# A change to a kernel

A Trainium2 kernel in Tile. Each change is traced through the code before it is run; then its result is given, and at the end why.

## The kernel

This version passes the check below.

~~~python
from contextlib import ExitStack
import concourse.bass as bass
import concourse.tile as tile
from concourse import mybir
from concourse.masks import make_identity
from concourse._compat import with_exitstack
F32 = mybir.dt.float32
I32 = mybir.dt.int32
AF = mybir.ActivationFunctionType
ALU = mybir.AluOpType
AX = mybir.AxisListType
PSUM = bass.MemoryType.PSUM
DRAM = bass.MemoryType.DRAM
P = 128
D = 256
KC = D // P
GC = 4
GE = GC * P
EPS = 1e-5
NEG = -1.0e30
@with_exitstack
def tile_gps_layer(ctx: ExitStack, tc: tile.TileContext, a: dict, out: bass.AP):
    nc = tc.nc
    x = a["x"]
    N = x.shape[0]
    NT = -(-N // P)
    NP = NT * P
    LAST = N - (NT - 1) * P
    NG = a["dst"].shape[0]
    EDIM = a["ea"].shape[2] // GC
    HEADS, DIMS = 4, 64
    CW = D + HEADS
    WW = CW + EDIM + 1
    L = a["Wq"].shape[0]
    MH, DH = 8, 32
    FF = a["W1"].shape[2]
    FC = FF // P
    NE = a["W1p"].shape[0]
    BLK = 4
    blocks = [list(range(s, min(s + BLK, NT))) for s in range(0, NT, BLK)]
    def rows(t):
        return P if t < NT - 1 else LAST
    def row_bc(ap, n):
        return bass.AP(tensor=ap.tensor, offset=ap.offset, ap=[[0, P], [1, n]])
    const = ctx.enter_context(tc.tile_pool(name="const", bufs=1))
    stat = ctx.enter_context(tc.tile_pool(name="stat", bufs=2))
    dram = ctx.enter_context(tc.tile_pool(name="dram", bufs=1, space=DRAM))
    persist = ctx.enter_context(tc.tile_pool(name="persist", bufs=1))
    ident = const.tile([P, P], F32, name="ident")
    make_identity(nc, ident)
    eps_c = const.tile([P, 1], F32, name="eps_c")
    nc.gpsimd.memset(eps_c, EPS)
    ones_c = const.tile([P, 1], F32, name="ones_c")
    nc.gpsimd.memset(ones_c, 1.0)
    iota_n = const.tile([P, P], F32, name="iota_n")
    nc.gpsimd.iota(iota_n, pattern=[[1, P]], base=0, channel_multiplier=0,
                   allow_small_or_imprecise_dtypes=True)
    xm = persist.tile([P, NT, D], F32, name="xm")
    xl_d = dram.tile([NP, D], F32, name="xl_d")
    r_d = dram.tile([NP, D], F32, name="r_d")
    def ln_stats(src, mv_t):
        st = stat.tile([P, nc.vector.BN_STATS_DIM], F32, name="bnst", bufs=4)
        nc.vector.bn_stats(st, src)
        nc.vector.bn_aggr(mv_t, st)
    def ln_rstd(mv):
        rstd = stat.tile([P, NT], F32, name="rstd")
        nc.scalar.activation(rstd, mv[:, :, 1], AF.Sqrt, bias=eps_c)
        nc.vector.reciprocal(rstd, rstd)
        return rstd
    def normalize(dst, src, mv, rstd, t):
        nc.vector.tensor_scalar(dst, src, mv[:, t, 0:1], rstd[:, t:t + 1],
                                op0=ALU.subtract, op1=ALU.mult)
    with ExitStack() as g:
        gc = g.enter_context(tc.tile_pool(name="gc", bufs=1))
        gw = g.enter_context(tc.tile_pool(name="gw", bufs=2))
        wlr = gc.tile([P, KC, 2 * D], F32, name="wlr")
        nc.sync.dma_start(wlr, a["wlrT"].rearrange("(k p) o -> p k o", p=P))
        blr = gc.tile([P, 2 * D], F32, name="blr")
        nc.sync.dma_start(blr, row_bc(a["blr"], 2 * D))
        att = gc.tile([P, D], F32, name="att")
        nc.sync.dma_start(att, row_bc(a["att"], D))
        gbias = gc.tile([P, D], F32, name="gbias")
        nc.sync.dma_start(gbias, row_bc(a["gbias"], D))
        wez = gc.tile([GC * EDIM, GC, D], F32, name="wez")
        nc.gpsimd.memset(wez, 0.0)
        for c in range(GC):
            nc.sync.dma_start(wez[c * EDIM:(c + 1) * EDIM, c, :], a["weT"])
        GJ = a["dstg"].shape[1]
        GPP = a["dstg"].shape[0]
        dstg = gw.tile([GPP, GJ, GE], I32, name="dstg", bufs=1)
        nc.sync.dma_start(dstg, a["dstg"])
        dmin = gc.tile([GPP, GJ], F32, name="dmin")
        dmax = gc.tile([GPP, GJ], F32, name="dmax")
        nc.vector.tensor_reduce(dmin, dstg, axis=AX.X, op=ALU.min)
        nc.vector.tensor_reduce(dmax, dstg, axis=AX.X, op=ALU.max)
        t_lo = gc.tile([GPP, GJ, NT], F32, name="t_lo")
        nc.gpsimd.iota(t_lo, pattern=[[0, GJ], [P, NT]], base=0, channel_multiplier=0,
                       allow_small_or_imprecise_dtypes=True)
        t_hi = gc.tile([GPP, GJ, NT], F32, name="t_hi")
        nc.gpsimd.iota(t_hi, pattern=[[0, GJ], [P, NT]], base=P, channel_multiplier=0,
                       allow_small_or_imprecise_dtypes=True)
        g_up = gc.tile([GPP, GJ, NT], F32, name="g_up")
        nc.gpsimd.iota(g_up, pattern=[[1, GJ], [0, NT]], base=1, channel_multiplier=GJ,
                       allow_small_or_imprecise_dtypes=True)
        g_dn = gc.tile([GPP, GJ, NT], F32, name="g_dn")
        nc.gpsimd.iota(g_dn, pattern=[[-1, GJ], [0, NT]], base=NG, channel_multiplier=-GJ,
                       allow_small_or_imprecise_dtypes=True)
        nc.vector.tensor_tensor(t_hi, t_hi, dmin[:, :, None].to_broadcast([GPP, GJ, NT]), op=ALU.is_gt)
        nc.vector.tensor_tensor(t_lo, t_lo, dmax[:, :, None].to_broadcast([GPP, GJ, NT]), op=ALU.is_le)
        nc.vector.tensor_mul(t_lo, t_lo, t_hi)
        span = gc.tile([GPP, 2, NT], F32, name="span")
        for k, gi in enumerate((g_up, g_dn)):
            nc.vector.tensor_mul(gi, gi, t_lo)
            nc.vector.tensor_reduce(span[:, k, :], gi.rearrange("p j t -> p t j"), axis=AX.X, op=ALU.max)
        rng_i = gc.tile([1, 2, NT], I32, name="rng_i")
        with tc.tile_pool(name="ps_rng", bufs=1, space=PSUM) as pr:
            sp_t = pr.tile([2 * NT, GPP], F32, name="sp_t")
            nc.tensor.transpose(sp_t, span.rearrange("p k t -> p (k t)"), ident[:GPP, :GPP])
            sp_m = gc.tile([2 * NT, 1], F32, name="sp_m")
            nc.vector.tensor_reduce(sp_m, sp_t, axis=AX.X, op=ALU.max)
            sp_r = pr.tile([1, 2 * NT], F32, name="sp_r")
            nc.tensor.transpose(sp_r, sp_m, ident[:2 * NT, :2 * NT])
            up_dn = gc.tile([1, 2, NT], F32, name="up_dn")
            nc.vector.tensor_copy(up_dn.rearrange("p k t -> p (k t)"), sp_r)
            rng = gc.tile([1, 2, NT], F32, name="rng")
            nc.vector.tensor_scalar(rng[:, 0, :], up_dn[:, 1, :], -1.0, float(NG), op0=ALU.mult, op1=ALU.add)
            nc.vector.tensor_sub(rng[:, 1, :], up_dn[:, 0, :], rng[:, 0, :])
            nc.vector.tensor_scalar_max(rng[:, 1, :], rng[:, 1, :], 0.0)
            nc.vector.tensor_scalar_min(rng[:, 0, :], rng[:, 0, :], float(NG - 1))
            nc.vector.tensor_copy(rng_i, rng)
        mv0 = stat.tile([P, NT, 2], F32, name="mv")
        if LAST < P:
            nc.gpsimd.memset(xm[:, NT - 1, :], 0.0)
        for t in range(NT):
            nc.sync.dma_start(xm[:rows(t), t, :], x[t * P:t * P + rows(t), :])
            ln_stats(xm[:, t, :], mv0[:, t, :])
        rstd0 = ln_rstd(mv0)
        xl = gc.tile([P, NT, D], F32, name="xl")
        xr = gc.tile([P, NT, D], F32, name="xr")
        with tc.tile_pool(name="ps_pr", bufs=2, space=PSUM) as pp:
            for t in range(NT):
                normalize(xm[:, t, :], xm[:, t, :], mv0, rstd0, t)
                pt = pp.tile([P, KC, P], F32, name="pt")
                for k in range(KC):
                    nc.tensor.transpose(pt[:, k, :], xm[:, t, k * P:(k + 1) * P], ident)
                xt = gw.tile([P, KC, P], F32, name="xt", bufs=3)
                nc.scalar.copy(xt, pt)
                pj = pp.tile([P, 2 * D], F32, name="pj")
                for k in range(KC):
                    nc.tensor.matmul(pj, lhsT=xt[:, k, :], rhs=wlr[:, k, :],
                                     start=(k == 0), stop=(k == KC - 1))
                nc.vector.tensor_add(xl[:, t, :], pj[:, :D], blr[:, :D])
                nc.vector.tensor_add(xr[:, t, :], pj[:, D:], blr[:, D:])
                nc.sync.dma_start(xl_d[t * P:(t + 1) * P, :], xl[:, t, :])
        ps_s = g.enter_context(tc.tile_pool(name="ps_s", bufs=1, space=PSUM))
        ps_a = g.enter_context(tc.tile_pool(name="ps_a", bufs=2, space=PSUM))
        ps_o = g.enter_context(tc.tile_pool(name="ps_o", bufs=1, space=PSUM))
        ps_e = g.enter_context(tc.tile_pool(name="ps_e", bufs=1, space=PSUM))
        ps_m = g.enter_context(tc.tile_pool(name="ps_m", bufs=1, space=PSUM))
        ps_c = g.enter_context(tc.tile_pool(name="ps_c", bufs=1, space=PSUM))
        def node_tile(t):
            l1, (base,) = nc.values_load_multi_w_load_instructions(
                rng_i[0:1, 0, t:t + 1], min_val=0, max_val=NG - 1, bass_reorder=False)
            l2, (count,) = nc.values_load_multi_w_load_instructions(
                rng_i[0:1, 1, t:t + 1], min_val=0, max_val=NG, bass_reorder=False)
            for ld in (*l1, *l2):
                tc.chain_iter_dep("node_tile", getattr(ld, "ins", ld))
            m_run = gw.tile([P, HEADS], F32, name="m_run")
            acc = gw.tile([P, D + HEADS], F32, name="acc")
            lsum = gw.tile([P, EDIM + 1], F32, name="lsum")
            nc.vector.memset(m_run, NEG)
            nc.vector.memset(acc, 0.0)
            nc.vector.memset(lsum, 0.0)
            def load(pipe, iv):
                gi = nc.s_assert_within(
                    base + iv, 0, NG - 1,
                    skip_runtime_bounds_check_because="base + count <= NG and iv < count")
                si = pipe.intermediate_tile([P, GC], I32)
                di = pipe.intermediate_tile([P, GC], I32)
                ea = pipe.intermediate_tile([P, GC * EDIM], F32)
                xg = pipe.intermediate_tile([P, GC, D], F32)
                nc.sync.dma_start(si, a["src"][bass.ds(gi, 1)].rearrange("g p c -> (g p) c"))
                nc.sync.dma_start(di, a["dst"][bass.ds(gi, 1)].rearrange("g p c -> (g p) c"))
                nc.sync.dma_start(ea, a["ea"][bass.ds(gi, 1)].rearrange("g p c -> (g p) c"))
                for c in range(GC):
                    nc.gpsimd.indirect_dma_start(
                        out=xg[:, c, :], out_offset=None, in_=xl_d[:, :],
                        in_offset=bass.IndirectOffsetOnAxis(ap=si[:, c:c + 1], axis=0))
                return di, ea, xg
            def score(pipe, iv, tiles):
                di, ea, xg = tiles
                oh = pipe.intermediate_tile([P, GC, P], F32)
                oht = pipe.intermediate_tile([P, GC, P], F32)
                pen = pipe.intermediate_tile([P, GC, P], F32)
                al = pipe.intermediate_tile([P, GC, HEADS], F32)
                dl = gw.tile([P, GC], F32, name="dl")
                nc.vector.tensor_scalar_add(dl, di, -float(t * P))
                for c in range(GC):
                    nc.vector.tensor_scalar(oh[:, c, :], iota_n, dl[:, c:c + 1], None, op0=ALU.is_equal)
                po = ps_o.tile([P, GC, P], F32, name="po")
                for c in range(GC):
                    nc.tensor.transpose(po[:, c, :], oh[:, c, :], ident)
                nc.scalar.copy(oht, po)
                nc.scalar.activation(pen, po, AF.Copy, bias=NEG, scale=-NEG)
                pe = ps_e.tile([GC * EDIM, P], F32, name="pe", tag="pe")
                nc.tensor.transpose(pe, ea, ident)
                eat = gw.tile([GC * EDIM, P], F32, name="eat")
                nc.scalar.copy(eat, pe)
                ps = ps_s.tile([P, GC, D], F32, name="ps")
                for c in range(GC):
                    nc.tensor.matmul(ps[:, c, :], lhsT=eat, rhs=wez[:, c, :], start=True, stop=False)
                    nc.tensor.matmul(ps[:, c, :], lhsT=oht[:, c, :], rhs=xr[:, t, :], start=False, stop=True)
                s = gw.tile([P, GC, D], F32, name="s")
                nc.vector.tensor_add(s, ps, xg)
                nc.vector.scalar_tensor_tensor(s, s, 0.2, s, op0=ALU.mult, op1=ALU.max)
                nc.gpsimd.tensor_mul(s, s, att[:, None, :].to_broadcast([P, GC, D]))
                nc.vector.tensor_reduce(al, s.rearrange("p c (h d) -> p c h d", h=HEADS), axis=AX.X, op=ALU.add)
                xk = pipe.intermediate_tile([P, GC, D], F32)
                nc.scalar.copy(xk, xg)
                w = pipe.intermediate_tile([P, GC, WW], F32)
                nc.gpsimd.tensor_copy(w[:, :, CW:WW - 1], ea.rearrange("p (c k) -> p c k", c=GC))
                nc.gpsimd.memset(w[:, :, WW - 1:], 1.0)
                return w, xk, oh, oht, pen, al
            def merge(pipe, iv, tiles):
                w, xg, oh, oht, pen, al = tiles
                gm = gw.tile([P, HEADS], F32, name="gm")
                for h in range(HEADS):
                    pa = ps_a.tile([P, GC, P], F32, name="pa")
                    for c in range(GC):
                        nc.tensor.transpose(pa[:, c, :], al[:, c, h:h + 1].to_broadcast([P, P]), ident)
                    scr = gw.tile([P, GC, P], F32, name="scr")
                    nc.vector.tensor_tensor_reduce(
                        scr, pa, pen, scale=1.0, scalar=NEG, op0=ALU.add, op1=ALU.max,
                        accum_out=gm[:, h:h + 1])
                m_new = gw.tile([P, HEADS], F32, name="m_new")
                nc.vector.tensor_max(m_new, m_run, gm)
                sc = gw.tile([P, HEADS], F32, name="sc")
                nc.vector.tensor_sub(sc, m_run, m_new)
                nc.scalar.activation(sc, sc, AF.Exp)
                nc.vector.tensor_copy(m_run, m_new)
                pm = ps_m.tile([P, GC, HEADS], F32, name="pm", tag="pm")
                for c in range(GC):
                    nc.tensor.matmul(pm[:, c, :], lhsT=oht[:, c, :], rhs=m_new, start=True, stop=True)
                ex = w[:, :, D:CW]
                d = gw.tile([P, GC, HEADS], F32, name="d")
                nc.vector.tensor_sub(d, al, pm)
                nc.vector.tensor_scalar_min(d, d, 0.0)
                nc.scalar.activation(ex, d, AF.Exp)
                nc.gpsimd.tensor_mul(
                    w[:, :, :D].rearrange("p c (h d) -> p c h d", h=HEADS),
                    xg.rearrange("p c (h d) -> p c h d", h=HEADS),
                    ex[:, :, :, None].to_broadcast([P, GC, HEADS, DIMS]))
                pc = ps_c.tile([P, WW], F32, name="pc")
                for c in range(GC):
                    nc.tensor.matmul(pc, lhsT=oh[:, c, :], rhs=w[:, c, :], start=(c == 0), stop=(c == GC - 1))
                nc.vector.tensor_mul(acc[:, :D].rearrange("p (h d) -> p h d", h=HEADS),
                                     acc[:, :D].rearrange("p (h d) -> p h d", h=HEADS),
                                     sc[:, :, None].to_broadcast([P, HEADS, DIMS]))
                nc.vector.tensor_mul(acc[:, D:], acc[:, D:], sc)
                nc.vector.tensor_add(acc, acc, pc[:, :CW])
                nc.vector.tensor_add(lsum, lsum, pc[:, CW:])
            tc.For_i_pipelined([load, score, merge], 0, count, pool=gw, unroll=4, name=f"edges{t}")
            xo = gw.tile([P, D], F32, name="xo")
            if rows(t) < P:
                nc.gpsimd.memset(xo, 0.0)
            nc.sync.dma_start(xo[:rows(t)], x[t * P:t * P + rows(t), :])
            dg = gw.tile([P, 1], F32, name="dg")
            after = nc.vector.tensor_scalar_max(dg, lsum[:, EDIM:], 1.0)
            tc.chain_iter_dep("node_tile", after.ins)
            nc.vector.reciprocal(dg, dg)
            nc.vector.tensor_scalar(lsum[:, :EDIM], lsum[:, :EDIM], dg, None, op0=ALU.mult)
            pe = ps_e.tile([EDIM, P], F32, name="pes", tag="pe")
            nc.tensor.transpose(pe, lsum[:, :EDIM], ident)
            lat = gw.tile([EDIM, P], F32, name="lat")
            nc.scalar.copy(lat, pe)
            pc = ps_c.tile([P, D], F32, name="pcs", tag="pc")
            nc.tensor.matmul(pc, lhsT=lat, rhs=wez[:EDIM, 0, :], start=True, stop=True)
            s = gw.tile([P, D], F32, name="ss", tag="s")
            nc.vector.tensor_add(s, xl[:, t, :], xr[:, t, :])
            nc.vector.tensor_add(s, s, pc)
            nc.vector.scalar_tensor_tensor(s, s, 0.2, s, op0=ALU.mult, op1=ALU.max)
            nc.vector.tensor_mul(s, s, att)
            al = gw.tile([P, HEADS], F32, name="als")
            nc.vector.tensor_reduce(al, s.rearrange("p (h d) -> p h d", h=HEADS), axis=AX.X, op=ALU.add)
            m_new = gw.tile([P, HEADS], F32, name="mfs")
            nc.vector.tensor_max(m_new, m_run, al)
            e2 = gw.tile([P, 2, HEADS], F32, name="e2")
            nc.vector.tensor_sub(e2[:, 0, :], m_run, m_new)
            nc.vector.tensor_sub(e2[:, 1, :], al, m_new)
            nc.scalar.activation(e2, e2, AF.Exp)
            den = gw.tile([P, HEADS], F32, name="den")
            nc.vector.tensor_mul(den, acc[:, D:], e2[:, 0, :])
            nc.vector.tensor_add(den, den, e2[:, 1, :])
            nc.vector.tensor_scalar_add(den, den, 1e-16)
            nc.vector.reciprocal(den, den)
            nc.vector.tensor_mul(e2, e2, den[:, None, :].to_broadcast([P, 2, HEADS]))
            ob = gw.tile([P, D], F32, name="ob")
            def hd(v):
                return v.rearrange("p (h d) -> p h d", h=HEADS)
            nc.vector.tensor_mul(hd(ob), hd(acc[:, :D]), e2[:, 0, :, None].to_broadcast([P, HEADS, DIMS]))
            nc.vector.tensor_mul(hd(s), hd(xl[:, t, :]), e2[:, 1, :, None].to_broadcast([P, HEADS, DIMS]))
            nc.vector.tensor_add(ob, ob, s)
            nc.vector.tensor_add(ob, ob, gbias)
            nc.vector.tensor_scalar_max(s, ob, -85.0)
            nc.scalar.activation(s, s, AF.Exp, scale=-1.0)
            nc.vector.tensor_scalar_add(s, s, 1.0)
            nc.vector.reciprocal(s, s)
            nc.vector.tensor_mul(ob, ob, s)
            nc.vector.tensor_add(xo, xo, xm[:, t, :])
            nc.vector.tensor_add(xo, xo, ob)
            nc.sync.dma_start(r_d[t * P:(t + 1) * P, :], xo)
        for t in range(NT):
            node_tile(t)
    def evac_affine(k, dst, src, gcol, bcol):
        if k % 2 == 0:
            nc.scalar.activation(dst, src, AF.Identity, bias=bcol, scale=gcol)
        else:
            nc.vector.tensor_scalar(dst, src, gcol, bcol, op0=ALU.mult, op1=ALU.add)
    with ExitStack() as g:
        mw = g.enter_context(tc.tile_pool(name="mw", bufs=2))
        mc = g.enter_context(tc.tile_pool(name="mc", bufs=1))
        big = g.enter_context(tc.tile_pool(name="big", bufs=3))
        wk = g.enter_context(tc.tile_pool(name="wk", bufs=2))
        ps_a = g.enter_context(tc.tile_pool(name="ps_a2", bufs=4, space=PSUM))
        ps_t = g.enter_context(tc.tile_pool(name="ps_t2", bufs=2, space=PSUM))
        QS = DH ** -0.25
        def big_tile(shape, name):
            return big.tile(shape, F32, name=name, tag="big")
        bmask = mc.tile([P, P], F32, name="bmask")
        nc.gpsimd.memset(bmask, 0.0)
        for h in range(P // DH):
            nc.gpsimd.memset(bmask[h * DH:(h + 1) * DH, h * DH:(h + 1) * DH], 1.0)
        def transposed(blk, get, name, evac):
            pt = ps_t.tile([P, KC, BLK * P], F32, name="pt2")
            for i, t in enumerate(blk):
                src = get(i, t)
                for k in range(KC):
                    nc.tensor.transpose(pt[:, k, i * P:(i + 1) * P], src[:, k * P:(k + 1) * P], ident)
            for k in range(KC):
                evac(k, pt[:, k, :len(blk) * P])
        mv = stat.tile([P, NT, 2], F32, name="mv")
        for t in range(NT):
            ln_stats(xm[:, t, :], mv[:, t, :])
        for i in range(L):
            wqkv = mw.tile([P, KC, 3 * D], F32, name="wqkv")
            for j, nm in enumerate(("Wq", "Wk", "Wv")):
                nc.sync.dma_start(wqkv[:, :, j * D:(j + 1) * D], a[nm][i].rearrange("(k p) o -> p k o", p=P))
            wo = mw.tile([P, KC, D], F32, name="wo")
            nc.sync.dma_start(wo, a["Wo"][i].rearrange("(k p) o -> p k o", p=P))
            w1 = mw.tile([P, KC, FF], F32, name="w1")
            nc.sync.dma_start(w1, a["W1"][i].rearrange("(k p) f -> p k f", p=P))
            w2 = mw.tile([P, FC, D], F32, name="w2")
            nc.sync.dma_start(w2, a["W2"][i].rearrange("(f p) o -> p f o", p=P))
            vec = {}
            for nm, n in (("ln1_g", KC), ("ln1_b", KC), ("ln2_g", KC), ("ln2_b", KC), ("b1", FC)):
                vec[nm] = mw.tile([P, n], F32, name=nm)
                nc.sync.dma_start(vec[nm], a[nm][i])
            bo = mw.tile([P, D], F32, name="bo")
            nc.sync.dma_start(bo, row_bc(a["bo"][i], D))
            b2 = mw.tile([P, D], F32, name="b2")
            nc.sync.dma_start(b2, row_bc(a["b2"][i], D))
            def hidden_in(blk, mv, rstd, gn, bn, bias):
                ht = wk.tile([P, KC, BLK * P], F32, name="ht")
                def get(_, t):
                    xh = wk.tile([P, D], F32, name="xh", bufs=3)
                    normalize(xh, xm[:, t, :], mv, rstd, t)
                    nc.gpsimd.tensor_add(xm[:, t, :], xm[:, t, :], bias)
                    return xh
                transposed(blk, get, "ht", lambda k, p: evac_affine(
                    k, ht[:, k, :len(blk) * P], p, vec[gn][:, k:k + 1], vec[bn][:, k:k + 1]))
                return ht
            rstd = ln_rstd(mv)
            k_all = big_tile([P, NT, D], "k_all")
            v_all = big_tile([P, NT, D], "v_all")
            q_t = big_tile([P, KC, NP], "q_t")
            gm = wk.tile([P, D], F32, name="gmk")
            for blk in blocks:
                ht = hidden_in(blk, mv, rstd, "ln1_g", "ln1_b", bo)
                nb = len(blk)
                qs = wk.tile([P, BLK, MH, DH], F32, name="qs")
                qm = wk.tile([P, BLK, MH], F32, name="qm")
                for j, t in enumerate(blk):
                    pq = ps_a.tile([P, 2 * D], F32, name="pq", tag="a")
                    pv = ps_a.tile([P, D], F32, name="pv", tag="a")
                    for k in range(KC):
                        nc.tensor.matmul(pq, lhsT=ht[:, k, j * P:(j + 1) * P], rhs=wqkv[:, k, :2 * D],
                                         start=(k == 0), stop=(k == KC - 1))
                    for k in range(KC):
                        nc.tensor.matmul(pv, lhsT=ht[:, k, j * P:(j + 1) * P], rhs=wqkv[:, k, 2 * D:],
                                         start=(k == 0), stop=(k == KC - 1))
                    pqh = pq[:, :D].rearrange("p (h d) -> p h d", h=MH)
                    nc.vector.tensor_reduce(qm[:, j, :], pqh, axis=AX.X, op=ALU.max)
                    nc.vector.tensor_sub(qs[:, j], pqh, qm[:, j, :, None].to_broadcast([P, MH, DH]))
                    nc.scalar.copy(k_all[:, t, :], pq[:, D:])
                    nc.scalar.copy(v_all[:, t, :], pv)
                    if t == 0:
                        nc.gpsimd.tensor_copy(gm, k_all[:, t, :])
                    else:
                        r = rows(t)
                        nc.vector.tensor_max(gm[:r], gm[:r], k_all[:r, t, :])
                nc.scalar.activation(qs[:, :nb], qs[:, :nb], AF.Exp, scale=QS)
                qd = wk.tile([P, BLK, MH], F32, name="qd")
                nc.vector.tensor_reduce(qd[:, :nb], qs[:, :nb], axis=AX.X, op=ALU.add)
                nc.vector.reciprocal(qd[:, :nb], qd[:, :nb])
                for j in range(nb):
                    nc.gpsimd.tensor_mul(qs[:, j], qs[:, j], qd[:, j, :, None].to_broadcast([P, MH, DH]))
                c0 = blk[0] * P
                transposed(blk, lambda j, t: qs[:, j].rearrange("p h d -> p (h d)"), "qt",
                           lambda k, p: nc.scalar.copy(q_t[:, k, c0:c0 + nb * P], p))
            pg = ps_t.tile([P, KC, BLK * P], F32, name="pt2")
            cm = wk.tile([P, KC], F32, name="cm")
            for k in range(KC):
                nc.tensor.transpose(pg[:, k, :P], gm[:, k * P:(k + 1) * P], ident)
                nc.vector.tensor_reduce(cm[:, k:k + 1], pg[:, k, :P], axis=AX.X, op=ALU.max)
            kmb = wk.tile([P, D], F32, name="kmb")
            pb = ps_a.tile([P, D], F32, name="pb", tag="a")
            for k in range(KC):
                nc.tensor.transpose(pb[:, k * P:(k + 1) * P], cm[:, k:k + 1].to_broadcast([P, P]), ident)
            nc.vector.tensor_copy(kmb, pb)
            for n, blk in enumerate(blocks):
                ks = k_all[:, blk[0]:blk[-1] + 1, :]
                eng = nc.vector if n % 3 else nc.gpsimd
                eng.tensor_sub(ks, ks, kmb[:, None, :].to_broadcast([P, len(blk), D]))
                nc.scalar.activation(ks, ks, AF.Exp, scale=QS)
            pc = ps_a.tile([P, KC * P + KC], F32, name="pctx", tag="a")
            for j in range(KC):
                js = slice(j * P, (j + 1) * P)
                for t in range(NT):
                    r = rows(t)
                    nc.tensor.matmul(pc[:, js], lhsT=v_all[:r, t, js], rhs=k_all[:r, t, js],
                                     start=(t == 0), stop=(t == NT - 1))
                for t in range(NT):
                    r = rows(t)
                    nc.tensor.matmul(pc[:, KC * P + j:KC * P + j + 1], lhsT=k_all[:r, t, js], rhs=ones_c[:r],
                                     start=(t == 0), stop=(t == NT - 1))
            ct = wk.tile([P, KC, P], F32, name="ct")
            nc.vector.tensor_mul(ct, pc[:, :KC * P].rearrange("p (k d) -> p k d", k=KC),
                                 bmask[:, None, :].to_broadcast([P, KC, P]))
            kd = wk.tile([P, KC], F32, name="kd")
            nc.vector.reciprocal(kd, pc[:, KC * P:])
            cw = wk.tile([P, KC, D], F32, name="cw")
            for j in range(KC):
                pw = ps_a.tile([P, D], F32, name="pw", tag="a")
                nc.tensor.matmul(pw, lhsT=ct[:, j, :], rhs=wo[:, j, :], start=True, stop=True)
                nc.vector.tensor_scalar(cw[:, j, :], pw, kd[:, j:j + 1], None, op0=ALU.mult)
            mv = stat.tile([P, NT, 2], F32, name="mv")
            for t in range(NT):
                py = ps_a.tile([P, D], F32, name="py", tag="a")
                for k in range(KC):
                    nc.tensor.matmul(py, lhsT=q_t[:, k, t * P:(t + 1) * P], rhs=cw[:, k, :],
                                     start=(k == 0), stop=(k == KC - 1))
                nc.vector.tensor_add(xm[:, t, :], xm[:, t, :], py)
                ln_stats(xm[:, t, :], mv[:, t, :])
            rstd = ln_rstd(mv)
            mv2 = stat.tile([P, NT, 2], F32, name="mv")
            for blk in blocks:
                ht = hidden_in(blk, mv, rstd, "ln2_g", "ln2_b", b2)
                w = len(blk) * P
                hid = big_tile([P, FC, BLK * P], "hid")
                for f in range(FC):
                    ph = ps_a.tile([P, BLK * P], F32, name="ph", tag="a")
                    for k in range(KC):
                        nc.tensor.matmul(ph[:, :w], lhsT=w1[:, k, f * P:(f + 1) * P], rhs=ht[:, k, :w],
                                         start=(k == 0), stop=(k == KC - 1))
                    nc.scalar.activation(hid[:, f, :w], ph[:, :w], AF.Gelu, bias=vec["b1"][:, f:f + 1])
                for j, t in enumerate(blk):
                    py = ps_a.tile([P, D], F32, name="py", tag="a")
                    for f in range(FC):
                        nc.tensor.matmul(py, lhsT=hid[:, f, j * P:(j + 1) * P], rhs=w2[:, f, :],
                                         start=(f == 0), stop=(f == FC - 1))
                    nc.vector.tensor_add(xm[:, t, :], xm[:, t, :], py)
                    if i < L - 1:
                        ln_stats(xm[:, t, :], mv2[:, t, :])
            mv = mv2
        mv = stat.tile([P, NT, 2], F32, name="mv")
        for t in range(NT):
            rt = wk.tile([P, D], F32, name="rt", bufs=3)
            nc.sync.dma_start(rt, r_d[t * P:(t + 1) * P, :])
            nc.vector.tensor_add(xm[:, t, :], xm[:, t, :], rt)
            ln_stats(xm[:, t, :], mv[:, t, :])
    with ExitStack() as g:
        ec = g.enter_context(tc.tile_pool(name="ec", bufs=1))
        ew = g.enter_context(tc.tile_pool(name="ew", bufs=2))
        wk = g.enter_context(tc.tile_pool(name="wk3", bufs=2))
        ps_a = g.enter_context(tc.tile_pool(name="ps_a3", bufs=6, space=PSUM))
        ps_t = g.enter_context(tc.tile_pool(name="ps_t3", bufs=2, space=PSUM))
        def expert_weights(e):
            w1 = ew.tile([P, KC, FF], F32, name="ew1")
            w2 = ew.tile([P, FC, D], F32, name="ew2")
            b1 = ew.tile([P, FC], F32, name="eb1")
            s1, s2, sb = (a["W1s"], a["W2s"], a["b1s"]) if e == 0 else (
                a["W1p"][e - 1], a["W2p"][e - 1], a["b1p"][e - 1])
            nc.sync.dma_start(w1, s1.rearrange("(k p) f -> p k f", p=P))
            nc.sync.dma_start(w2, s2.rearrange("(f p) o -> p f o", p=P))
            nc.sync.dma_start(b1, sb)
            return w1, w2, b1
        wr = ec.tile([P, KC, NE], F32, name="wr")
        nc.sync.dma_start(wr, a["Wr"].rearrange("(k p) e -> p k e", p=P))
        b2s = ec.tile([P, D], F32, name="b2s")
        nc.sync.dma_start(b2s, row_bc(a["b2s"], D))
        b2p = ec.tile([NE, D], F32, name="b2p")
        nc.sync.dma_start(b2p, a["b2p"])
        order = ec.tile([P, NE], F32, name="order")
        nc.gpsimd.iota(order, pattern=[[-1, NE]], base=NE, channel_multiplier=0,
                       allow_small_or_imprecise_dtypes=True)
        xf_t = ec.tile([P, KC, NP], F32, name="xf_t")
        lg = ec.tile([P, NT, NE], F32, name="lg")
        rstd = ln_rstd(mv)
        for t in range(NT):
            xh = wk.tile([P, D], F32, name="xh3", bufs=3)
            normalize(xh, xm[:, t, :], mv, rstd, t)
            nc.gpsimd.tensor_add(xm[:, t, :], xm[:, t, :], b2s)
            pt = ps_t.tile([P, KC, P], F32, name="pt3")
            for k in range(KC):
                nc.tensor.transpose(pt[:, k, :], xh[:, k * P:(k + 1) * P], ident)
            nc.scalar.copy(xf_t[:, :, t * P:(t + 1) * P], pt)
            pr = ps_a.tile([P, NE], F32, name="pr", tag="a")
            for k in range(KC):
                nc.tensor.matmul(pr, lhsT=xf_t[:, k, t * P:(t + 1) * P], rhs=wr[:, k, :],
                                 start=(k == 0), stop=(k == KC - 1))
            nc.vector.tensor_copy(lg[:, t, :], pr)
        def bc(v):
            return v[:, :, None].to_broadcast([P, NT, NE])
        red = ec.tile([P, NT], F32, name="red")
        nc.vector.tensor_reduce(red, lg, axis=AX.X, op=ALU.max)
        nc.vector.tensor_sub(lg, lg, bc(red))
        nc.scalar.activation(lg, lg, AF.Exp)
        nc.vector.tensor_reduce(red, lg, axis=AX.X, op=ALU.add)
        nc.vector.reciprocal(red, red)
        nc.vector.tensor_mul(lg, lg, bc(red))
        top = ec.tile([P, 2, NT], F32, name="top")
        pick = ec.tile([P, 2, NT, NE], F32, name="pick")
        for n in range(2):
            nc.vector.tensor_reduce(top[:, n, :], lg, axis=AX.X, op=ALU.max)
            nc.vector.tensor_tensor(pick[:, n], lg, bc(top[:, n, :]), op=ALU.is_equal)
            nc.vector.tensor_mul(pick[:, n], pick[:, n], order[:, None, :].to_broadcast([P, NT, NE]))
            nc.vector.tensor_reduce(red, pick[:, n], axis=AX.X, op=ALU.max)
            nc.vector.tensor_tensor(pick[:, n], pick[:, n], bc(red), op=ALU.is_equal)
            if n == 0:
                nc.vector.scalar_tensor_tensor(lg, pick[:, n], -2.0, lg, op0=ALU.mult, op1=ALU.add)
        nc.vector.tensor_add(red, top[:, 0, :], top[:, 1, :])
        nc.vector.reciprocal(red, red)
        for n in range(2):
            nc.vector.tensor_mul(top[:, n, :], top[:, n, :], red)
            nc.vector.tensor_mul(pick[:, n], pick[:, n], bc(top[:, n, :]))
        mask = ec.tile([P, NT, NE], F32, name="mask")
        nc.vector.tensor_add(mask, pick[:, 0], pick[:, 1])
        for t in range(NT):
            pt = ps_t.tile([NE, P], F32, name="ptm", tag="pt3")
            nc.tensor.transpose(pt, mask[:, t, :], ident)
            mt = wk.tile([NE, P], F32, name="mt")
            nc.vector.tensor_copy(mt, pt)
            pb = ps_a.tile([P, D], F32, name="pbb", tag="a")
            nc.tensor.matmul(pb, lhsT=mt, rhs=b2p, start=True, stop=True)
            nc.vector.tensor_add(xm[:, t, :], xm[:, t, :], pb)
        for e in range(NE + 1):
            w1, w2, b1 = expert_weights(e)
            for blk in blocks:
                c0, w = blk[0] * P, len(blk) * P
                hid = wk.tile([P, FC, BLK * P], F32, name="hid3")
                for f in range(FC):
                    ph = ps_a.tile([P, BLK * P], F32, name="ph3", tag="a")
                    for k in range(KC):
                        nc.tensor.matmul(ph[:, :w], lhsT=w1[:, k, f * P:(f + 1) * P],
                                         rhs=xf_t[:, k, c0:c0 + w], start=(k == 0), stop=(k == KC - 1))
                    nc.scalar.activation(hid[:, f, :w], ph[:, :w], AF.Gelu, bias=b1[:, f:f + 1])
                for j, t in enumerate(blk):
                    py = ps_a.tile([P, D], F32, name="py3", tag="a")
                    for f in range(FC):
                        nc.tensor.matmul(py, lhsT=hid[:, f, j * P:(j + 1) * P], rhs=w2[:, f, :],
                                         start=(f == 0), stop=(f == FC - 1))
                    if e == 0:
                        nc.vector.tensor_add(xm[:, t, :], xm[:, t, :], py)
                    else:
                        nc.vector.scalar_tensor_tensor(xm[:, t, :], py, mask[:, t, e - 1:e], xm[:, t, :],
                                                       op0=ALU.mult, op1=ALU.add)
                    if e == NE:
                        r = rows(t)
                        nc.sync.dma_start(out[t * P:t * P + r, :], xm[:r, t, :])
_OUTS = [((3125, 256), "float32")]
def _layout(inp):
    import numpy as np
    def cols(v):
        v = np.asarray(v)
        lead = v.shape[:-1]
        v = v.reshape(lead + (v.shape[-1] // P, P))
        return np.ascontiguousarray(np.swapaxes(v, -1, -2))
    def padded(v, n, fill):
        v = np.asarray(v)
        rest = np.full((n - v.shape[0],) + v.shape[1:], fill, v.dtype)
        return np.concatenate([v, rest])
    n = inp["x"].shape[0]
    n_nodes = -(-n // P) * P
    e = inp["src"].shape[0]
    ng = -(-e // GE)
    ng += ng % 2
    src = padded(inp["src"], ng * GE, 0)
    dst = padded(inp["dst"], ng * GE, n_nodes)
    ea = padded(inp["edge_attr_16"], ng * GE, 0)
    o = {
        "x": inp["x"],
        "src": src.reshape(ng, P, GC),
        "dst": dst.reshape(ng, P, GC),
        "dstg": dst.reshape(-1, 2, GE),
        "ea": ea.reshape(ng, P, GC * ea.shape[1]),
        "wlrT": np.concatenate([np.asarray(inp["L0_gnn_W_l"]).T, np.asarray(inp["L0_gnn_W_r"]).T], 1),
        "blr": np.concatenate([np.asarray(inp["L0_gnn_b_l"]), np.asarray(inp["L0_gnn_b_r"])]),
        "weT": np.asarray(inp["L0_gnn_W_e"]).T,
        "att": np.asarray(inp["L0_gnn_att"]).reshape(-1),
        "gbias": inp["L0_gnn_bias"],
    }
    for k in ("Wq", "Wk", "Wv", "Wo", "bo", "W1", "W2", "b2"):
        o[k] = inp["L0_mix_" + k]
    for k in ("ln1_g", "ln1_b", "ln2_g", "ln2_b", "b1"):
        o[k] = cols(inp["L0_mix_" + k])
    for k in ("Wr", "W1s", "W2s", "b2s", "W1p", "W2p", "b2p"):
        o[k] = inp["L0_ffn_" + k]
    for k in ("b1s", "b1p"):
        o[k] = cols(inp["L0_ffn_" + k])
    return {k: np.ascontiguousarray(np.asarray(v)) for k, v in o.items()}
def kernel(**inputs):
    import numpy as np
    import concourse.bacc as bacc
    from concourse.bass_utils import run_bass_kernel_spmd
    arrays = _layout(inputs)
    nc = bacc.Bacc("TRN2", target_bir_lowering=False, num_devices=1)
    feed, args = {}, {}
    for name, v in arrays.items():
        feed[f"in_{name}_dram"] = v
        args[name] = nc.dram_tensor(f"in_{name}_dram", v.shape, mybir.dt.from_np(v.dtype),
                                    kind="ExternalInput").ap()
    shape, dtype = _OUTS[0]
    out = nc.dram_tensor("out_0_dram", shape, mybir.dt.from_np(np.dtype(dtype)), kind="ExternalOutput").ap()
    with tile.TileContext(nc) as tc:
        tile_gps_layer(tc, args, out)
    r = run_bass_kernel_spmd(nc, [feed], core_ids=[0])
    return r.results[0]["out_0_dram"]
~~~

## The check

Each version is built for the chip and then run in the instruction-level simulator with its race detector on. The run must end, and the outputs must be finite and agree with the reference within bounds. A version can fail by a data race, a semaphore race, a deadlock, NaN or inf, wrong values, a read of memory that it has not written, or a refusal by the build. The simulator fills memory that was never written with NaN and refuses most reads of bytes that still belong to an earlier tile. Tile gives a tile its slot at its first write; tiles of one tag take their slots in the order in which the code first writes them, while other ready work may be reordered; a deadlock over slots is found when the kernel is built. The race detector takes semaphore waits and drains, with what follows from them, as order. Queue order serves between TensorE's matmuls and transposes, except in the row-tile case below; on another engine it does not order a compute instruction's write after an earlier compute instruction's read, whatever the distance. It also counts as data races, when nothing orders them, two engines on one PSUM bank and 32-partition quadrant, reads included; two matmuls from different row tiles of one tiling mode into one bank and quadrant; and two Pool instructions in which different Q7 cores both read or both write the same 16 partitions, the cores being counted from each operand's start partition. A wait on an engine's compute instruction covers its earlier compute instructions. Most reads of SBUF or PSUM bytes last written under another tensor's name are refused, padding included.

## Change 1, to the kernel above

~~~diff
--- before.py
+++ after.py
@@ -452,7 +452,7 @@
                 nc.vector.tensor_add(xm[:, t, :], xm[:, t, :], py)
                 ln_stats(xm[:, t, :], mv[:, t, :])
             rstd = ln_rstd(mv)
-            mv2 = stat.tile([P, NT, 2], F32, name="mv")
+            mv = stat.tile([P, NT, 2], F32, name="mv")
             for blk in blocks:
                 ht = hidden_in(blk, mv, rstd, "ln2_g", "ln2_b", b2)
                 w = len(blk) * P
@@ -469,15 +469,11 @@
                         nc.tensor.matmul(py, lhsT=hid[:, f, j * P:(j + 1) * P], rhs=w2[:, f, :],
                                          start=(f == 0), stop=(f == FC - 1))
                     nc.vector.tensor_add(xm[:, t, :], xm[:, t, :], py)
-                    if i < L - 1:
-                        ln_stats(xm[:, t, :], mv2[:, t, :])
-            mv = mv2
-        mv = stat.tile([P, NT, 2], F32, name="mv")
-        for t in range(NT):
-            rt = wk.tile([P, D], F32, name="rt", bufs=3)
-            nc.sync.dma_start(rt, r_d[t * P:(t + 1) * P, :])
-            nc.vector.tensor_add(xm[:, t, :], xm[:, t, :], rt)
-            ln_stats(xm[:, t, :], mv[:, t, :])
+                    if i == L - 1:
+                        rt = wk.tile([P, D], F32, name="rt", bufs=3)
+                        nc.sync.dma_start(rt, r_d[t * P:(t + 1) * P, :])
+                        nc.gpsimd.tensor_add(xm[:, t, :], xm[:, t, :], rt)
+                    ln_stats(xm[:, t, :], mv[:, t, :])
     with ExitStack() as g:
         ec = g.enter_context(tc.tile_pool(name="ec", bufs=1))
         ew = g.enter_context(tc.tile_pool(name="ew", bufs=2))
~~~

### Trace

1. The diff, hunk by hunk.
- Hunk 1: the tile of pool `stat`, tag "mv", shape [128, NT, 2] fp32, allocated after `rstd = ln_rstd(mv)`, is bound to the Python name `mv` and no longer to `mv2`.
- Hunk 2: `ln_stats` in the feed-forward block loses its guard `i < L - 1` and writes `mv`. The line `mv = mv2` goes. The trailing allocation of "mv" and the loop over t that loaded `rt`, added it and took statistics go. For `i == L - 1` the load of `rt` (pool `wk`, bufs=3) from `r_d` and the add into `xm[:, t, :]` move inside the block loop. The add moves from VectorE to GpSimd.

2. Numbers. The output has 3125 rows, so NT = ceil(3125/128) = 25, LAST = 3125 − 24·128 = 53 and NP = 3200. `blocks` holds [0..3], [4..7], up to [20..23], then [24]: seven blocks. L comes from `a["Wq"].shape[0]`, and its value is not printed. Layer i = 0 is reached for any L ≥ 1.

3. Which tile does `hidden_in(blk, mv, rstd, "ln2_g", "ln2_b", b2)` receive? Within one layer there are these tiles of tag "mv":
- A is the tile coming into the layer, read by `ln_rstd(mv)` and by the "ln1" call.
- B is allocated before the attention output loop and written for all 25 t by `ln_stats(xm[:, t, :], mv[:, t, :])`.
- C is the allocation in hunk 1.
Before the change, C was named `mv2`, so the "ln2" call received B. After the change, `mv = stat.tile(...)` runs before `for blk in blocks:`, so the name points to C when the call is traced. `hidden_in` takes `mv` as a parameter and passes it to `normalize(xh, xm[:, t, :], mv, rstd, t)`. That call therefore reads C.

4. What does `normalize` read? `nc.vector.tensor_scalar(dst, src, mv[:, t, 0:1], rstd[:, t:t + 1], ...)`. The scale `rstd` was computed from B one line before the rebinding, so it is right. The mean is `C[:, t, 0:1]`, a pointer scalar of 4 bytes per partition at byte offset 8·t.

5. Who writes C before that read? The only writer is `nc.vector.bn_aggr(mv_t, st)` through `ln_stats(xm[:, t, :], mv[:, t, :])` at the end of the inner loop over `enumerate(blk)`. Running layer 0 by hand:
- Block [0..3]: `transposed` calls `get` for t = 0, 1, 2, 3, which reads C at offsets 0, 8, 16, 24. C has no write yet. The writes of `C[:, 0..3, :]` follow only after `ht`, `hid`, `py` and the add into `xm`, all of which depend on those reads.
- Block [12..15]: it reads `C[:, 12..15, 0]`. By then only entries 0 to 11 have writes in program order.
- Block [24]: it reads `C[:, 24, 0]`, and the write of entry 24 comes after it.
Every read of C in this loop comes before the write of the same bytes. The first access to C at all is a read, in layer 0, block 0, t = 0. No reordering can help, because the write of `C[:, 0, :]` needs `xm[:, 0, :]` plus `py`, which needs `ht`, which needs the read.

6. What do those bytes hold? The pool `stat` has bufs=2, so tag "mv" has two slots of 25·2·4 = 200 bytes of data per partition. The tiles of the tag, in order of first write, are `mv0`, A, B, C. `mv0` and A fill both slots completely, since each writes all 25 entries. B reuses a released slot, and C needs one while or after B is live. Whichever slot C is given, it was last written under an earlier tile of the tag. The check states that a tile gets its slot at its first write, and that most reads of bytes that still belong to an earlier tile are refused. The bytes are therefore stale data of another tile, not NaN fill. How the builder places a tile whose first traced access is a read is not printed, and the Trainium skill does not say. A refusal at build time is thus possible, but the printed lines do not show one.

7. Can slots of "mv" deadlock? B's last reader is now `ln_rstd(mv)`, so B is released earlier than before. A's last reader is the "ln1" `normalize` for t = 24, well before C is touched. At C's first write, at most one other tile of the tag is live. In the next layer C becomes A, and the new B is written after C's "ln1" reads are traced, with the second slot free. Two slots suffice, and no cycle appears among written tiles. Whether the early read of C could leave the scheduler waiting for a slot that comes only at the dependent write is the same unprinted builder behaviour as in step 6.

8. The moved `rt` load. `nc.sync.dma_start(rt, r_d[t * P:(t + 1) * P, :])` reads 128 rows of 256 fp32. `node_tile(t)` wrote the same rows with `nc.sync.dma_start(r_d[t * P:(t + 1) * P, :], xo)`. For t = 24, `xo` was zeroed by `nc.gpsimd.memset(xo, 0.0)` before 53 rows were loaded, so all 3200 rows are written. `r_d` is a pool tile, so the dependence is tracked. The tag "rt" keeps bufs=3 in the same pool `wk`, and the space does not grow. Each `rt` has one reader, the add that follows it, so trips t = 0, 1, 2 take three slots and t = 3 takes the first one released.

9. The add on GpSimd. `nc.gpsimd.tensor_add(xm[:, t, :], xm[:, t, :], rt)` has three SBUF operands, and no PSUM operand, which the Trainium skill, page "GPSIMD Engine Reference", states this engine cannot reach. All operands start at partition 0 and span 128, so each Q7 core touches its own 16 partitions. Its Pool neighbour `nc.gpsimd.tensor_add(xm[:, t, :], xm[:, t, :], bias)` has the same layout, so no two cores meet on one group of partitions. The chain on `xm[:, t, :]` is the VectorE add of `py`, the GpSimd add of `rt`, then `bn_stats` on VectorE. These are accesses to one tracked tile, and Tile generates the waits.

10. The removed loop held no explicit wait. The third phase reads `mv` through `ln_rstd(mv)` and `normalize`. After the last layer the name points to C, with all 25 entries written after `rt` was added. That part matches the old order of sums: `xm` + `py` + `rt`, then statistics.

11. Weighing. The move of `rt` and the engine change close in steps 8 to 10. The rebinding in hunk 1 leaves a fault on every schedule: the "ln2" `normalize` reads `C[:, 0, 0:1]` before any write under that tile. Wrong means and wrong outputs would follow, but the refused read is met before any output is compared. A build refusal or a build-time deadlock is possible and rests on unseen builder behaviour. The forecast is a read of bytes that still hold another tile's data, in layer 0, block [0..3].

Verdict before the run: it reads memory that it has not written, or goes out of bounds (chance of passing: 2 in 100).

### Result

The version read memory that it had not written, or went out of bounds.

~~~text
RuntimeError: Attempt to read data for sbuf tensor mv_52767 (id: 6510) accessed memory that's potentially conflicting with
  - mv_51778 (line 341, id: 6383)
~~~

## Trying a fix

Steps 3 to 6 found it. The refused read is of `mv_52767`, tile C; line 341, counted back from the hunk's 452, allocates `mv_51778`, tile A. A repair can keep B named `mv` until the last "ln2" call and write C under another name.

~~~diff
--- before.py
+++ after.py
@@ -453,5 +453,5 @@
                 ln_stats(xm[:, t, :], mv[:, t, :])
             rstd = ln_rstd(mv)
-            mv = stat.tile([P, NT, 2], F32, name="mv")
+            mv2 = stat.tile([P, NT, 2], F32, name="mv")
             for blk in blocks:
                 ht = hidden_in(blk, mv, rstd, "ln2_g", "ln2_b", b2)
@@ -474,5 +474,6 @@
                         nc.sync.dma_start(rt, r_d[t * P:(t + 1) * P, :])
                         nc.gpsimd.tensor_add(xm[:, t, :], xm[:, t, :], rt)
-                    ln_stats(xm[:, t, :], mv[:, t, :])
+                    ln_stats(xm[:, t, :], mv2[:, t, :])
+            mv = mv2
     with ExitStack() as g:
         ec = g.enter_context(tc.tile_pool(name="ec", bufs=1))
~~~

The "ln2" `normalize` reads B, written for all 25 tiles, and `mv2` is written only by `ln_stats`. After the loop `mv` names C for the next layer or the third phase. B and C are live together, which fills the two slots of tag "mv"; A is released before C is written, and B before the next layer's B. The `rt` load and the GpSimd add stay in the block loop, with tracked tiles and three slots. Little risk remains. Chance of passing: 95 in 100.

The patched version passed the check.

The run confirms that the patched version passes the check; it was not run on a chip. The patch cures the fault: the "ln2" `normalize` takes mean and `rstd` from one written tile, with no order added. It gives up the single name `mv` of hunk 1 and keeps the statistics, the `rt` load and the GpSimd add in the block loop. That move passed only together with the rest. The repair did not have to use these names: any naming by which the "ln2" call receives B while `ln_stats` writes C would do.

## Why change 1 failed

The deciding rule is the check's: most reads of bytes that still belong to an earlier tile are refused, this one included. Before the change, the separate name `mv2` protected the call, since `mv` went on naming the tile written in the attention output loop.

By the code a chip would be harmed too: it would subtract stale means from `xm` (not run).

The trace in hindsight. Steps 3 and 5 decided it, and both hold: the name `mv` leads to the new tile, and each read of `C[:, t, 0]` by the "ln2" call stands ahead of its only write. Step 6 chose stale data over NaN fill, and the message names an earlier "mv" tile as the conflict. Steps 6 and 7 left open a refusal or a slot deadlock at build time; the result settles that neither came first. The patched version keeps the moved `rt` load and the GpSimd add, which agrees with steps 8 to 10 in the simulator only.

To carry over. When a change renames a tile variable to a name already in use, check which tile each later use of that name receives at trace time. Confirm that this tile has a write to those bytes before its first read.
